# A change to a kernel

A Trainium2 kernel in raw Bass. Each change is traced through the code before it is run; then its result is given, and at the end why.

## The inputs

From the reference program:

~~~python
kernel_name = 'mk_seq_postln_d1_jaxref_r8_83fcb6'
~~~

The reference program's inputs, by name, type and shape:

~~~text
L0_attn_X: float32 [1, 2048, 256]
L0_attn_Wq: float32 [256, 256]
L0_attn_bq: float32 [256]
L0_attn_Wk: float32 [256, 256]
L0_attn_bk: float32 [256]
L0_attn_Wv: float32 [256, 256]
L0_attn_bv: float32 [256]
L0_attn_Wo: float32 [256, 256]
L0_attn_bo: float32 [256]
L0_ffn_w_gate: int8 [256, 1024]
L0_ffn_w_up: int8 [256, 1024]
L0_ffn_w_down: int8 [1024, 256]
L0_ffn_s_gate: float32 [1024]
L0_ffn_s_up: float32 [1024]
L0_ffn_s_down: float32 [256]
~~~

## The kernel

This version passes the check below. Parts that the changes do not touch are left out, as marked.

~~~python
import numpy as np
import concourse.bass as bass
from concourse import mybir
from contextlib import ExitStack
def layer_program(nc, X, Wq, bq, Wk, bk, Wv, bv, Wo, bo, w_gate, w_up, w_down, s_gate, s_up, s_down, out):
    f32, f32r, bf16 = mybir.dt.float32, mybir.dt.float32r, mybir.dt.bfloat16
    i8, i32 = mybir.dt.int8, mybir.dt.int32
    ALU = mybir.AluOpType
    ACT = mybir.ActivationFunctionType
    AXX = mybir.AxisListType.X
    MAX_ACROSS = bass.bass_isa.ReduceOp.max
    P = 128
    S, HID = X.shape[1], X.shape[2]
    NH = 16
    HD = HID // NH
    INTER = s_gate.shape[0]
    KO = HID // P
    TT = S // P
    CW = 512
    CH = S // CW
    TPC = TT // CH
    MT = INTER // P
    HPB = P // HD
    NQ = 4
    QUADS = NH // NQ
    STEPS = CH * QUADS
    UPS = TT
    UW = CW // HD
    SHIFT_ROWS = 2
    PROD = 1 + SHIFT_ROWS
    ROWS = PROD + 3 * HD
    HALF = 64
    VW = HD + 1
    NSLOT = 2
    SCALE = float(HD) ** -0.5
    SAFE = 40.0
    EPS = 1e-5
    with ExitStack() as ctx:
        arena_at = (nc.sbuf_base + 63) // 64 * 64
        place_at = [arena_at]
        def place(name, shape, dt, at=None):
            size = int(np.prod(shape[1:])) * {f32: 4, f32r: 4, i32: 4, bf16: 2, i8: 1}[dt]
            where = place_at[0] if at is None else at
            if at is None:
                place_at[0] += (size + 63) // 64 * 64
            return nc.alloc_sbuf_tensor_at(name, shape, dt, offset=where)
        def region(size):
            at = place_at[0]
            place_at[0] += size
            return at
        KB = 1024
# ... lines 52 to 62 left out
        sdown_b = place("sdown_b", [P, HID], f32)
# ... lines 64 to 76 left out
        stats = place("stats", [P, TT, 6], f32)
        mean_var = place("mean_var", [P, TT, 2], f32)
        var_eps = place("var_eps", [P, TPC], f32)
        rstd = place("rstd", [P, TT], f32)
        neg_mean = place("neg_mean", [P, TT], f32)
        warm = place("warm", [P, TPC], f32)
        minus_half = place("minus_half", [P, TPC], f32)
# ... lines 84 to 86 left out
        x_by = x_tok[:].rearrange("p (j c) n -> p j c n", c=CH)
        at_parts = region(32 * KB)
        k_part = [place(f"k_part{i}", [P, 2, S], f32r, at_parts + 16 * KB * i) for i in range(KO)]
        wd = place("wd", [P, MT, HID], f32r, at_parts + 16 * KB)
        r_tmp = place("r_tmp", [P, TPC, HID], f32, at_parts + 24 * KB)
        out_tmp = place("out_tmp", [P, TPC, HID], f32, at_parts + 28 * KB)
# ... lines 93 to 102 left out
        h_hi = place("h_hi", [P, MT, CW], f32r, at + 16 * KB)
        h_lo = place("h_lo", [P, MT, CW], f32r, at + 32 * KB)
# ... lines 105 to 114 left out
        at_dram = nc.dram_tensor("at_dram", [CH, HD, NH, VW, UW], f32).ap()
        ps = ctx.enter_context(nc.psum_tensor("ps", [P, 8, CW], f32))
        ACC = 6
        def sem(name):
            return ctx.enter_context(nc.semaphore(name))
# ... lines 120 to 171 left out
        ln1_sum = sem("ln1_sum")
# ... lines 173 to 178 left out
        yt_ready = sem("yt_ready")
        gate_up_psum = sem("gate_up_psum")
        gate_up_free = sem("gate_up_free")
        silu_done = sem("silu_done")
        h_hi_ready = sem("h_hi_ready")
        h_ready = sem("h_ready")
        down_psum = sem("down_psum")
        down_free = sem("down_free")
        ln2_sum = sem("ln2_sum")
        ln2_stat = sem("ln2_stat")
        ln2_gate = sem("ln2_gate")
        ln2_aggr = sem("ln2_aggr")
        ln2_var = sem("ln2_var")
        ln2_rstd = sem("ln2_rstd")
        ln2_ready = sem("ln2_ready")
        tail_sum = sem("tail_sum")
        tail_mean = sem("tail_mean")
        tail_scaled = sem("tail_scaled")
        stored = sem("stored")
        block = ctx.enter_context(nc.Block())
        x_view = X.rearrange("a (j d c u) n -> (a j) d u c n", d=CH, c=CH, u=UW)
        out_view = out.rearrange("a (j d c u) n -> (a c) d u j n", d=CH, c=CH, u=UW)
        FFN_BANK = 7
        SCALE_AT, WO_AT, TURN_AT = 7, 10, 13
        LAST = CH - 1
        QK = [(c, k) for c in range(CH) for k in (0, 2, 1, 3)]
        NQK = len(QK)
        QK_BANKS = 4
        X_BANK = 6
        WARM_BANK, WARM_BEFORE, WARM_BEHIND = 5, 24, 8
        V_BANK = [4, 5, 2, 3, 4, 5, 7, 6]
        NORM_BANK = [6, 7, 0, 1]
        LAST_SQUARES = NQK - 4
        QUERY = 16 * 2 * NQ
        SHIFT = 16 * NQ
        def loaded(s):
            return QUERY + (s // 2) * (QUERY + SHIFT)
        def keys_of(quad):
            return 16 * 2 * NQ * 2 if quad == 0 else 16 * (2 * NQ + 2)
        def part_of(c, k, part):
            if k < 2:
                return qy[:, c, k, part, :]
            return k_part[k - 2][:, part, c * CW:(c + 1) * CW]
        @block.sync
        def _(sp):
            def load_weight(i, w):
                sp.dma_start(w_raw[:, i, :].rearrange("p (k n) -> p k n", k=KO),
                             w.rearrange("(k p) n -> p k n", p=P)).then_inc(w_loaded[i], 16)
            def load_x(j):
                for d in range(CH):
                    sp.dma_start(x_tok[UW * d:UW * (d + 1), TPC * j:TPC * (j + 1), :], x_view[j, d]
                                 ).then_inc(x_loaded[j], 16)
            for d in range(2):
                sp.dma_start(x_tok[UW * d:UW * (d + 1), 0:TPC, :], x_view[0, d]).then_inc(x_loaded[0], 16)
            load_weight(1, Wk)
            load_x(1)
# ... lines 235 to 239 left out
            sp.dma_start(wo[:], Wo.rearrange("(k p) n -> p k n", p=P)).then_inc(w_loaded[3], 16)
            sp.dma_start(sdown_b[:], s_down.partition_broadcast(P)).then_inc(scales_loaded, 16)
            sp.dma_start(sgate_c[:], s_gate.rearrange("(k p) -> p k", p=P),
                         allow_slow_non_contiguous=True).then_inc(scales_loaded, 16)
# ... lines 244 to 257 left out
            def load_k(quad, hh, first=0, last=S):
                h, base = NQ * quad + hh, HALF * (hh % 2) + PROD
                row, ko = HD * (h % HPB), h // HPB
                dst, src = k_stack[quad].bitcast(f32), k_part[ko].bitcast(f32)
                sp.dma_start(dst[base:base + 2 * HD, hh // 2, first:last],
                             src[row:row + HD, 0:2, first:last]).then_inc(k_loaded[quad], 16)
                sp.dma_start(dst[base + 2 * HD:base + 3 * HD, hh // 2, first:last],
                             src[row:row + HD, 0, first:last]).then_inc(k_loaded[quad], 16)
# ... lines 266 to 273 left out
            def load_queries(s, slot, done):
                for hh in range(NQ):
                    load_q(s, slot, hh, done)
            def load_shift(s, slot, done):
                for hh in range(NQ):
                    at, row = HALF * (hh % 2) + 1, NQ * s + hh
                    sp.dma_start(q_slot[slot].bitcast(f32)[at:at + SHIFT_ROWS, hh // 2, :],
                                 shift.bitcast(f32)[row:row + 1, :, :]).then_inc(done, 16)
            def move_out(s):
                c = s // QUADS
                for hh in range(NQ):
                    sp.dma_start(at_dram[c, :, NQ * (s % QUADS) + hh, :, :].rearrange("r d u -> d r u"),
                                 attn_q[s % 2][32 * hh:32 * hh + VW, :, :]).then_inc(at_put[s % 2], 16)
            def move_in(c):
                for i in range(2):
                    sp.wait_ge(at_put[i], 16 * NQ * (QUADS // 2) * (c + 1))
                if c:
                    sp.wait_ge(wo_psum, 2 * c)
                for ko in range(KO):
                    sp.dma_start(at32[:, ko, :, :], at_dram[c, HPB * ko:HPB * (ko + 1), :, :, :]
                                 .rearrange("r h d u -> (r h) d u")).then_inc(at_moved, 16)
# ... lines 295 to 334 left out
                if s % QUADS == QUADS - 1:
                    move_in(s // QUADS)
            for c in range(LAST):
                sp.wait_ge(ln2_ready, c + 1)
                for d in range(CH):
                    sp.dma_start(out_view[c, d], out_tmp[UW * d:UW * (d + 1), :, :]).then_inc(stored, 16)
            for b in range(2):
                sp.wait_ge(ln2_ready, LAST + b + 1)
                sp.wait_ge(tail_scaled, b + 1)
                for d in range(2):
                    sp.dma_start(out_view[LAST, d, :, 2 * b:2 * b + 2, :], out_tmp[UW * d:UW * (d + 1), 2 * b:2 * b + 2, :]
                                 ).then_inc(stored, 16)
            sp.wait_ge(stored, 16 * CH * (LAST + 2))
        @block.gpsimd
        def _(pool):
            steps = [0]
            def then(instruction):
                steps[0] += 1
                instruction.then_inc(pool_step, 1)
                pool.wait_ge(pool_step, steps[0])
            then(nc.gpsimd.memset(ident[:], 0.0))
            nc.gpsimd.affine_select(out=ident[:], in_=ident[:], compare_op=ALU.not_equal, fill=1.0, base=0,
                                    pattern=[[-1, P]], channel_multiplier=1).then_inc(consts_ready, 1)
            then(nc.gpsimd.memset(head_sum[:], 1.0))
            then(nc.gpsimd.affine_select(out=head_sum[:], in_=head_sum[:], compare_op=ALU.is_ge, fill=0.0, base=0,
                                         pattern=[[-HD, 32]], channel_multiplier=1))
            nc.gpsimd.affine_select(out=head_sum[:], in_=head_sum[:], compare_op=ALU.is_ge, fill=0.0, base=HD - 1,
                                    pattern=[[HD, 32]], channel_multiplier=-1).then_inc(consts_ready, 1)
            nc.gpsimd.memset(minus_half[:], -0.5).then_inc(warm_ready, 1)
            pool.wait_ge(warm_ready, 1)
            for half in range(2):
                nc.gpsimd.memset(k_stack[0].bitcast(f32)[HALF * half:HALF * half + PROD, :, :], 1.0
                                 ).then_inc(ones_ready, 1)
                pool.wait_ge(ones_ready, half + 1)
            pool.wait_ge(w_ready, 3)
            nc.gpsimd.memset(v_all[:, :, :, HD:VW], 1.0).then_inc(v_ones, 1)
            for n in range(LAST_SQUARES):
                c, k = QK[n]
                part = part_of(c, k, 0).bitcast(f32)
                pool.wait_ge(hi_ready, n + 1)
                nc.gpsimd.tensor_tensor(squares[:, k, c * CW:(c + 1) * CW], part, part, ALU.mult
                                        ).then_inc(squares_pool, 1)
            pool.wait_ge(norms_ready, 3)
            nc.gpsimd.partition_all_reduce(norm_all[:], norm_qk[:], P, MAX_ACROSS).then_inc(norms_reduced, 1)
            pool.wait_ge(bo_loaded, 16)
            pool.wait_ge(xt_ready, 2 * CH)
            for t in range(0, TT, 2):
                nc.gpsimd.tensor_tensor(x_tok[:, t:t + 2, :], x_tok[:, t:t + 2, :],
                                        bo_b[:].unsqueeze(1).to_broadcast([P, 2, HID]), ALU.add
                                        ).then_inc(bo_added, 1)
            def ln1_power(c):
                pool.wait_ge(ln1_var, c + 1)
                nc.gpsimd.tensor_tensor(rstd[:, TPC * c:TPC * (c + 1)], var_eps[:], minus_half[:], ALU.pow
                                        ).then_inc(ln1_rstd, 1)
            pool.wait_ge(late_loaded, 16 * 3)
            for c in range(LAST):
                ln1_power(c)
            pool.wait_ge(scores_ready, 2 * UPS * (STEPS - QUADS + 1))
            nc.gpsimd.tensor_copy(wg[:], gate8[:].bitcast(i8)).then_inc(ffn_w_ready, 1)
            nc.gpsimd.tensor_copy(wu[:], up8[:].bitcast(i8)).then_inc(ffn_w_ready, 1)
            for quad in range(2, QUADS):
                pool.wait_ge(k_loaded[quad], keys_of(quad))
            nc.gpsimd.tensor_copy(wd[:], down8[:].bitcast(i8)).then_inc(ffn_w_ready, 1)
            ln1_power(LAST)
            for c in range(LAST):
                pool.wait_ge(ln2_var, c + 1)
                nc.gpsimd.tensor_tensor(rstd[:, 0:TPC], var_eps[:], minus_half[:], ALU.pow).then_inc(ln2_rstd, 1)
            pool.wait_ge(down_free, 2 * LAST + 1)
            nc.gpsimd.tensor_tensor(r_tmp[:, 0:2, :], r_tmp[:, 0:2, :], x_by[:, 0:2, LAST, :], ALU.add
                                    ).then_inc(tail_sum, 1)
            for b in range(2):
                pool.wait_ge(ln2_var, LAST + b + 1)
                nc.gpsimd.tensor_tensor(rstd[:, 2 * b:2 * b + 2], var_eps[:, 2 * b:2 * b + 2],
                                        minus_half[:, 0:2], ALU.pow).then_inc(ln2_rstd, 1)
        @block.scalar
        def _(act):
            for d in range(2, CH):
                act.dma_start(x_tok[UW * d:UW * (d + 1), 0:TPC, :], x_view[0, d]).then_inc(x_loaded[0], 16)
            act.dma_start(w_raw[:, 0, :].rearrange("p (k n) -> p k n", k=KO),
                          Wq.rearrange("(k p) n -> p k n", p=P)).then_inc(w_loaded[0], 16)
            act.dma_start(bq_c[:], bq.rearrange("(k p) -> p k", p=P),
                          allow_slow_non_contiguous=True).then_inc(bias_loaded, 16)
            act.dma_start(bk_c[:], bk.rearrange("(k p) -> p k", p=P),
                          allow_slow_non_contiguous=True).then_inc(bias_loaded, 16)
            act.wait_ge(warm_ready, 1)
            nc.scalar.activation(warm[:], minus_half[:], ACT.Exp).then_inc(warm_ready, 1)
            def hi_of_w(i):
                act.wait_ge(w_loaded[i], 16)
                nc.scalar.copy(w_hi[:, i, :, :], w_raw[:, i, :].rearrange("p (k n) -> p k n", k=KO)
                               ).then_inc(w_hi_ready, 1)
            def hi_of_x(c):
                for ko in range(KO):
                    t = KO * c + ko
                    act.wait_ge(xt_psum, t + 1)
                    nc.scalar.copy(xt_hi[:, ko, c * CW:(c + 1) * CW], ps[:, X_BANK + ko, :]
                                   ).then_inc(xt_hi_ready, 1)
# ... lines 431 to 434 left out
            for n, (c, k) in enumerate(QK):
                b_c = bq_c if k < 2 else bk_c
                if n == 0:
                    act.wait_ge(bias_loaded, 16 * 2)
                act.wait_ge(proj_psum, n + 1)
                nc.scalar.activation(part_of(c, k, 0), ps[:, n % QK_BANKS, :], ACT.Identity,
                                     bias=b_c[:, k % 2:k % 2 + 1]).then_inc(hi_ready, 1)
                if n >= LAST_SQUARES:
                    act.wait_ge(hi_ready, n + 1)
                    nc.scalar.activation(squares[:, k, c * CW:(c + 1) * CW], part_of(c, k, 0).bitcast(f32), ACT.Square
                                         ).then_inc(squares_act, 1)
                if n % 4 == 1 and c + 1 < CH:
                    hi_of_x(c + 1)
            act.wait_ge(v_psum, TT // 2)
            for g in range(2 * UPS * STEPS):
                u, p = g // 2, g % 2
                ring = g % 3
                act.wait_ge(scores_ready, g + 1)
                if p == 0 and u >= 3:
                    act.wait_ge(pv_done, u - 2)
                nc.scalar.activation(
                    probs[:, u % 3, 2 * p:2 * p + 2, :].rearrange("p a b -> p (a b)"),
                    ps[:, 2 * ring:2 * ring + 2, :].rearrange("p a b -> p (a b)"),
                    ACT.Exp, bias=0.0, scale=SCALE).then_inc(exp_done, 1)
            act.wait_ge(warm_ready, 2)
            nc.scalar.activation(warm[:], minus_half[:], ACT.Silu)
            act.wait_ge(scales_loaded, 16 * 3)
            def h_high(u):
                act.wait_ge(gate_up_free, u + 1)
                nc.scalar.copy(h_hi[:, u % MT, :], h32[:, u % 2, :]).then_inc(h_hi_ready, 1)
            for u in range(CH * MT):
                act.wait_ge(gate_up_psum, u + 1)
                if u >= 2:
                    act.wait_ge(gate_up_free, u - 1)
                nc.scalar.activation(sg[:, u % 2, :], ps[:, u % 2, :], ACT.Silu, scale=sgate_c[:, u % MT:u % MT + 1]
                                     ).then_inc(silu_done, 1)
                if u % MT:
                    h_high(u - 1)
                if u % MT == MT - 1:
                    h_high(u)
            act.wait_ge(stored, 16 * CH * LAST)
            for b in range(2):
                i = 2 * b
                act.wait_ge(tail_mean, b + 1)
                nc.scalar.activation(out_tmp[:, i, :], r_tmp[:, i, :], ACT.Identity, scale=rstd[:, i:i + 1],
                                     bias=neg_mean[:, i:i + 1]).then_inc(tail_scaled, 1)
                act.wait_ge(ln2_ready, LAST + b + 1)
                act.wait_ge(tail_scaled, b + 1)
                for d in range(2, CH):
                    act.dma_start(out_view[LAST, d, :, i:i + 2, :], out_tmp[UW * d:UW * (d + 1), i:i + 2, :]
                                  ).then_inc(stored, 16)
        @block.vector
        def _(dve):
            steps = [0]
            def then(instruction):
                steps[0] += 1
                instruction.then_inc(dve_step, 1)
                dve.wait_ge(dve_step, steps[0])
# ... lines 493 to 497 left out
            def lo_of_w(i):
                dve.wait_ge(w_hi_ready, i + 1)
                nc.vector.tensor_tensor(w_lo[:, i, :, :], w_raw[:, i, :].rearrange("p (k n) -> p k n", k=KO),
                                        w_hi[:, i, :, :].bitcast(f32), ALU.subtract).then_inc(w_ready, 1)
            def lo_of_x(c):
                for ko in range(KO):
                    dve.wait_ge(xt_hi_ready, KO * c + ko + 1)
                    nc.vector.tensor_tensor(xt_lo[:, ko, c * CW:(c + 1) * CW], ps[:, X_BANK + ko, :],
                                            xt_hi[:, ko, c * CW:(c + 1) * CW].bitcast(f32), ALU.subtract
                                            ).then_inc(xt_ready, 1)
# ... lines 508 to 525 left out
            def save_v(p):
                dve.wait_ge(v_psum, p + 1)
                nc.vector.tensor_tensor(
                    v_all[:, 2 * p:2 * p + 2, :, 0:HD],
                    ps[:, V_BANK[p], :].rearrange("p (t h d) -> p t h d", t=2, d=HD),
                    bv_b[:].rearrange("p (h d) -> p h d", d=HD).unsqueeze(1).to_broadcast([P, 2, NH, HD]),
                    ALU.add).then_inc(v_ready, 1)
# ... lines 533 to 540 left out
            def write_bound(slot):
                for half in range(2):
                    row = q_slot[slot][HALF * half:HALF * half + 1, :, :]
                    nc.vector.tensor_scalar(row, row.bitcast(f32), bound_neg[HALF * half:HALF * half + 1, 0:1], None,
                                            ALU.add).then_inc(bound_ready, 1)
# ... lines 546 to 553 left out
            with dve.If(need_exact > 0):
# ... lines 555 to 566 left out
                turned = ps[0:HALF, 0, :]
                nc.vector.tensor_scalar(shift[:, 0, :], turned, -1.0, None, ALU.mult).then_inc(gen_split, 1)
                dve.wait_ge(gen_split, 1)
                nc.vector.scalar_tensor_tensor(shift_rest[:], turned, -1.0, shift[:, 0, :].bitcast(f32), ALU.mult,
                                               ALU.subtract).then_inc(gen_split, 1)
                dve.wait_ge(gen_split, 2)
                nc.vector.tensor_copy(shift[:, 1, :], shift_rest[:]).then_inc(gen_split, 1)
            def save_attn(s):
                dve.wait_ge(pv_done, UPS * (s + 1))
                if s >= 2:
                    dve.wait_ge(at_put[s % 2], 16 * NQ * (s // 2))
                nc.vector.tensor_copy(attn_q[s % 2][:], ps[:, ACC, :].rearrange("p (u r) -> p r u", r=HD)
                                      ).then_inc(attn_saved, 1)
            def scale_attn(c):
                dve.wait_ge(at_moved, 16 * KO * (c + 1))
                nc.vector.reciprocal(den[:], at32[:, :, HD, :]).then_inc(den_ready, 1)
                dve.wait_ge(den_ready, c + 1)
                nc.vector.tensor_tensor(at32[:, :, 0:HD, :], at32[:, :, 0:HD, :],
                                        den[:].unsqueeze(2).to_broadcast([P, KO, HD, UW]), ALU.mult
                                        ).then_inc(attn_scaled, 1)
            def ln1_add(c, b):
                bank = FFN_BANK if c < LAST else 6 + b
                dve.wait_ge(wo_psum, 2 * c + b + 1)
                nc.vector.tensor_tensor(x_by[:, 2 * b:2 * b + 2, c, :], x_by[:, 2 * b:2 * b + 2, c, :],
                                        ps[:, bank, :].rearrange("p (a b) -> p a b", a=2), ALU.add
                                        ).then_inc(ln1_sum, 1)
            def ln1_stats(c):
                for j in range(TPC):
                    dve.wait_ge(ln1_sum, 2 * c + j // 2 + 1)
                    last = nc.vector.bn_stats(stats[:, TPC * c + j, :], x_by[:, j, c, :])
                then(last)
                for t in range(TPC * c, TPC * (c + 1)):
                    last = nc.vector.bn_aggr(mean_var[:, t, :], stats[:, t, :])
                then(last)
                if c:
                    dve.wait_ge(ln1_rstd, c)
                nc.vector.tensor_scalar(var_eps[:], mean_var[:, TPC * c:TPC * (c + 1), 1], EPS, None, ALU.add
                                        ).then_inc(ln1_var, 1)
            def ln1_scale(c):
                dve.wait_ge(ln1_rstd, c + 1)
                for j in range(TPC):
                    t = TPC * c + j
                    nc.vector.tensor_scalar(x_by[:, j, c, :], x_by[:, j, c, :], mean_var[:, t, 0:1], rstd[:, t:t + 1],
                                            ALU.subtract, ALU.mult).then_inc(ln1_ready, 1)
            def ln1_parts(c, ko):
                bank = FFN_BANK if c < LAST else 6 + ko
                dve.wait_ge(yt_psum, KO * c + ko + 1)
                nc.vector.tensor_copy(qy[:, c, ko, 0, :], ps[:, bank, :]).then_inc(yt_hi_ready, 1)
                dve.wait_ge(yt_hi_ready, KO * c + ko + 1)
                nc.vector.tensor_tensor(qy[:, c, ko, 1, :], ps[:, bank, :], qy[:, c, ko, 0, :].bitcast(f32), ALU.subtract
                                        ).then_inc(yt_ready, 1)
            dve.wait_ge(bo_added, TT // 2)
            for s in range(STEPS):
# ... lines 620 to 628 left out
                    ln1_parts(c, 0)
                    ln1_parts(c, 1)
            dve.wait_ge(scales_loaded, 16 * 3)
            def ln2_step(c, step):
                if step == 0:
                    for b in range(2):
                        dve.wait_ge(down_psum, c * TPC + 2 * b + 2)
                        nc.vector.tensor_tensor(r_tmp[:, 2 * b:2 * b + 2, :], ps[:, 4 + 2 * b:6 + 2 * b, 0:HID],
                                                sdown_b[:].unsqueeze(1).to_broadcast([P, 2, HID]), ALU.mult
                                                ).then_inc(down_free, 1)
                elif step == 1:
                    dve.wait_ge(down_free, 2 * c + 2)
                    nc.vector.tensor_tensor(r_tmp[:], r_tmp[:], x_by[:, :, c, :], ALU.add).then_inc(ln2_sum, 1)
                elif step == 2:
                    dve.wait_ge(ln2_sum, c + 1)
                    for i in range(TPC):
                        last = nc.vector.bn_stats(stats[:, i, :], r_tmp[:, i, :])
                    last.then_inc(ln2_stat, 1)
                elif step == 3:
                    dve.wait_ge(ln2_stat, c + 1)
                    for i in range(TPC):
                        last = nc.vector.bn_aggr(mean_var[:, i, :], stats[:, i, :])
                    last.then_inc(ln2_aggr, 1)
                    dve.wait_ge(ln2_aggr, c + 1)
                    nc.vector.tensor_scalar(var_eps[:], mean_var[:, 0:TPC, 1], EPS, None, ALU.add
                                            ).then_inc(ln2_var, 1)
                else:
                    dve.wait_ge(ln2_rstd, c + 1)
                    if c:
                        dve.wait_ge(stored, 16 * CH * c)
                    for i in range(TPC):
                        last = nc.vector.tensor_scalar(out_tmp[:, i, :], r_tmp[:, i, :], mean_var[:, i, 0:1],
                                                       rstd[:, i:i + 1], ALU.subtract, ALU.mult)
                    last.then_inc(ln2_ready, 1)
            def h_low(u):
                dve.wait_ge(h_hi_ready, u + 1)
                nc.vector.tensor_tensor(h_lo[:, u % MT, :], h32[:, u % 2, :], h_hi[:, u % MT, :].bitcast(f32),
                                        ALU.subtract).then_inc(h_ready, 1)
            for c in range(CH):
                for m in range(MT):
                    u = c * MT + m
                    if c and m < 5:
                        ln2_step(c - 1, m)
                    dve.wait_ge(silu_done, u + 1)
                    if u >= 2:
                        dve.wait_ge(h_ready, u - 1)
                    nc.vector.scalar_tensor_tensor(h32[:, u % 2, :], ps[:, 2 + u % 2, :], sup_c[:, m:m + 1],
                                                   sg[:, u % 2, :], ALU.mult, ALU.mult).then_inc(gate_up_free, 1)
                    if m:
                        h_low(u - 1)
                    if m == MT - 1:
                        h_low(u)
                    if u == SCALE_AT:
                        scale_attn(LAST)
                    if u == WO_AT - 1:
                        ln1_add(LAST, 0)
                        ln1_add(LAST, 1)
                        ln1_stats(LAST)
                    if u == WO_AT:
                        ln1_scale(LAST)
                    if u == TURN_AT - 1:
                        ln1_parts(LAST, 0)
                        ln1_parts(LAST, 1)
            def tail_scale_down(b):
                dve.wait_ge(down_psum, LAST * TPC + 2 * b + 2)
                nc.vector.tensor_tensor(r_tmp[:, 2 * b:2 * b + 2, :], ps[:, 4 + 2 * b:6 + 2 * b, 0:HID],
                                        sdown_b[:].unsqueeze(1).to_broadcast([P, 2, HID]), ALU.mult
                                        ).then_inc(down_free, 1)
            def tail_stats(b):
                for i in range(2 * b, 2 * b + 2):
                    last = nc.vector.bn_stats(stats[:, i, :], r_tmp[:, i, :])
                last.then_inc(ln2_stat, 1)
                dve.wait_ge(ln2_stat, LAST + b + 1)
                for i in range(2 * b, 2 * b + 2):
                    last = nc.vector.bn_aggr(mean_var[:, i, :], stats[:, i, :])
                last.then_inc(ln2_aggr, 1)
                dve.wait_ge(ln2_aggr, LAST + b + 1)
                nc.vector.tensor_scalar(var_eps[:, 2 * b:2 * b + 2], mean_var[:, 2 * b:2 * b + 2, 1], EPS, None,
                                        ALU.add).then_inc(ln2_var, 1)
            tail_scale_down(0)
            tail_scale_down(1)
            dve.wait_ge(down_free, 2 * CH)
            nc.vector.tensor_tensor(r_tmp[:, 2:4, :], r_tmp[:, 2:4, :], x_by[:, 2:4, LAST, :], ALU.add
                                    ).then_inc(ln2_sum, 1)
            dve.wait_ge(tail_sum, 1)
            tail_stats(0)
            dve.wait_ge(ln2_sum, CH)
            tail_stats(1)
            dve.wait_ge(stored, 16 * CH * LAST)
            for b in range(2):
                i = 2 * b
                dve.wait_ge(ln2_rstd, LAST + b + 1)
                nc.vector.scalar_tensor_tensor(neg_mean[:, i:i + 1], mean_var[:, i, 0:1], -1.0, rstd[:, i:i + 1],
                                               ALU.mult, ALU.mult).then_inc(tail_mean, 1)
                nc.vector.tensor_scalar(out_tmp[:, i + 1, :], r_tmp[:, i + 1, :], mean_var[:, i + 1, 0:1],
                                        rstd[:, i + 1:i + 2], ALU.subtract, ALU.mult).then_inc(ln2_ready, 1)
        @block.tensor
        def _(pe):
            def keep_busy(count):
                for _ in range(count):
                    nc.tensor.transpose(ps[:, WARM_BANK, 0:P], ident[:], ident[:])
# ... lines 730 to 742 left out
            keep_busy(WARM_BEHIND)
            def products(dst, hi_w, lo_w, hi_x, lo_x, first=False):
                terms = [(w, x, ko) for w, x in ((hi_w, hi_x), (hi_w, lo_x), (lo_w, hi_x)) for ko in range(KO)]
                for n, (w, x, ko) in enumerate(terms):
# ... lines 747 to 751 left out
            for n, (c, k) in enumerate(QK):
# ... lines 753 to 761 left out
                products(ps[:, n % QK_BANKS, :],
                         lambda ko: w_hi[:, i, ko, m * P:(m + 1) * P], lambda ko: w_lo[:, i, ko, m * P:(m + 1) * P],
                         lambda ko: xt_hi[:, ko, c * CW:(c + 1) * CW], lambda ko: xt_lo[:, ko, c * CW:(c + 1) * CW],
                         first=(n == 0)).then_inc(proj_psum, 1)
                if n % 4 == 1 and c + 1 < CH:
                    turn_x(c + 1)
# ... lines 768 to 865 left out
                                            probs[:, u % 3, hh, :], start=(kt == 0), stop=(kt == TT - 1))
                last.then_inc(pv_done, 1)
            def project_out(c, b):
                bank = FFN_BANK if c < LAST else 6 + b
                if b == 0:
                    pe.wait_ge(attn_scaled, c + 1)
                if c == 0 and b == 0:
                    pe.wait_ge(w_loaded[3], 16)
                if b == 0 and c == LAST:
                    pe.wait_ge(down_free, 2)
                if b == 0 and c:
                    pe.wait_ge(yt_ready, KO * c)
                if b == 1 and c < LAST:
                    pe.wait_ge(ln1_sum, 2 * c + 1)
                for half in range(2):
                    j = 2 * b + half
                    for ko in range(KO):
                        last = nc.tensor.matmul(ps[:, bank, half * HID:(half + 1) * HID],
                                                at32[:, ko, CH * j:CH * (j + 1), :].rearrange("p d u -> p (d u)"),
                                                wo[:, ko, :], start=(ko == 0), stop=(ko == KO - 1))
                last.then_inc(wo_psum, 1)
            def turn_y(c, ko):
                bank = FFN_BANK if c < LAST else 6 + ko
                if ko == 0:
                    pe.wait_ge(ln1_ready, TPC * (c + 1))
                elif c < LAST:
                    pe.wait_ge(yt_ready, KO * c + 1)
                for j in range(TPC):
                    last = nc.tensor.transpose(ps[:, bank, j * P:(j + 1) * P], x_by[:, j, c, ko * P:(ko + 1) * P],
                                               ident[:])
                last.then_inc(yt_psum, 1)
            UNITS = UPS * STEPS
# ... lines 898 to 911 left out
            def down(u):
                c, m = u // MT, u % MT
                pe.wait_ge(h_ready, u + 1)
                if u == 0:
                    pe.wait_ge(attn_saved, STEPS)
                if m == 0 and c == 1:
                    pe.wait_ge(yt_ready, KO * CH)
                if m == 0 and c >= 2:
                    pe.wait_ge(down_free, 2 * c)
                for i in range(TPC):
                    for j, h in enumerate((h_hi, h_lo)):
                        last = nc.tensor.matmul(ps[:, 4 + i, 0:HID], h[:, m, i * P:(i + 1) * P], wd[:, m, :],
                                                start=(m == 0 and j == 0), stop=(m == MT - 1 and j == 1))
                    if m == MT - 1:
                        last.then_inc(down_psum, 1)
            for u in range(CH * MT):
                c, m = u // MT, u % MT
                if u == WO_AT:
                    project_out(LAST, 0)
                    project_out(LAST, 1)
                if u == TURN_AT:
                    turn_y(LAST, 0)
                    turn_y(LAST, 1)
                if m == 0 and c < LAST:
                    pe.wait_ge(yt_ready, KO * (c + 1))
                if u >= 2:
                    pe.wait_ge(gate_up_free, u - 1)
                for w, bank in ((wg, u % 2), (wu, 2 + u % 2)):
                    for ko in range(KO):
                        for part in range(2):
                            last = nc.tensor.matmul(ps[:, bank, :], w[:, ko, m * P:(m + 1) * P], qy[:, c, ko, part, :],
                                                    start=(ko == 0 and part == 0), stop=(ko == KO - 1 and part == 1))
                last.then_inc(gate_up_psum, 1)
                if m == MT - 1:
                    for b in range(c * MT, (c + 1) * MT):
                        down(b)
_INS = ['L0_attn_X', 'L0_attn_Wq', 'L0_attn_bq', 'L0_attn_Wk', 'L0_attn_bk', 'L0_attn_Wv', 'L0_attn_bv', 'L0_attn_Wo',
        'L0_attn_bo', 'L0_ffn_w_gate', 'L0_ffn_w_up', 'L0_ffn_w_down', 'L0_ffn_s_gate', 'L0_ffn_s_up', 'L0_ffn_s_down']
def kernel(**inputs):
    import concourse.bacc as _bacc
    from concourse.bass_utils import run_bass_kernel_spmd as _run
    nc = _bacc.Bacc("TRN2", target_bir_lowering=False, num_devices=1)
    arrays, args = {}, []
    for name in _INS:
        a = np.ascontiguousarray(inputs[name])
        if a.dtype == np.int8:
            a = a.view(np.int32)
        arrays[f"in_{name}"] = a
        args.append(nc.dram_tensor(f"in_{name}", a.shape, mybir.dt.from_np(a.dtype), kind="ExternalInput").ap())
    shape = np.shape(inputs['L0_attn_X'])
    args.append(nc.dram_tensor("out_0", shape, mybir.dt.float32, kind="ExternalOutput").ap())
    layer_program(nc, *args)
    r = _run(nc, [arrays], core_ids=[0])
    return r.results[0]["out_0"]
~~~

## The check

Each version is built for the chip and then run in the instruction-level simulator with its race detector on. The run must end, and the outputs must be finite and agree with the reference within bounds. A version can fail by a data race, a semaphore race, a deadlock, NaN or inf, wrong values, a read of memory that it has not written, or a refusal by the build. The simulator fills memory that was never written with NaN and refuses most reads of bytes that still belong to an earlier tile.

## Change 1, to the kernel above

~~~diff
--- before.py
+++ after.py
@@ -191,16 +191,21 @@
         ln2_var = sem("ln2_var")
         ln2_rstd = sem("ln2_rstd")
         ln2_ready = sem("ln2_ready")
+        tail_scaled = sem("tail_scaled")
         tail_sum = sem("tail_sum")
-        tail_mean = sem("tail_mean")
-        tail_scaled = sem("tail_scaled")
+        tail_stat = sem("tail_stat")
+        tail_aggr = sem("tail_aggr")
+        tail_var = sem("tail_var")
+        tail_rstd = sem("tail_rstd")
+        tail_ready = sem("tail_ready")
         stored = sem("stored")
         block = ctx.enter_context(nc.Block())
         x_view = X.rearrange("a (j d c u) n -> (a j) d u c n", d=CH, c=CH, u=UW)
         out_view = out.rearrange("a (j d c u) n -> (a c) d u j n", d=CH, c=CH, u=UW)
         FFN_BANK = 7
-        SCALE_AT, WO_AT, TURN_AT = 7, 10, 13
         LAST = CH - 1
+        def late_bank(c, i, first):
+            return FFN_BANK if c < LAST else first + 2 * i
         QK = [(c, k) for c in range(CH) for k in (0, 2, 1, 3)]
         NQK = len(QK)
         QK_BANKS = 4
@@ -335,16 +340,14 @@
                 if s % QUADS == QUADS - 1:
                     move_in(s // QUADS)
             for c in range(LAST):
-                sp.wait_ge(ln2_ready, c + 1)
+                sp.wait_ge(ln2_ready, 2 * c + 2)
                 for d in range(CH):
                     sp.dma_start(out_view[c, d], out_tmp[UW * d:UW * (d + 1), :, :]).then_inc(stored, 16)
-            for b in range(2):
-                sp.wait_ge(ln2_ready, LAST + b + 1)
-                sp.wait_ge(tail_scaled, b + 1)
+            for i in range(TPC):
+                sp.wait_ge(tail_ready, i + 1)
                 for d in range(2):
-                    sp.dma_start(out_view[LAST, d, :, 2 * b:2 * b + 2, :], out_tmp[UW * d:UW * (d + 1), 2 * b:2 * b + 2, :]
-                                 ).then_inc(stored, 16)
-            sp.wait_ge(stored, 16 * CH * (LAST + 2))
+                    sp.dma_start(out_view[LAST, d, :, i, :], out_tmp[UW * d:UW * (d + 1), i, :]).then_inc(stored, 16)
+            sp.wait_ge(stored, 16 * CH * (LAST + TPC))
         @block.gpsimd
         def _(pool):
             steps = [0]
@@ -395,17 +398,17 @@
             for quad in range(2, QUADS):
                 pool.wait_ge(k_loaded[quad], keys_of(quad))
             nc.gpsimd.tensor_copy(wd[:], down8[:].bitcast(i8)).then_inc(ffn_w_ready, 1)
-            ln1_power(LAST)
             for c in range(LAST):
+                pool.wait_ge(down_free, 2 * c + 2)
+                nc.gpsimd.tensor_tensor(r_tmp[:], r_tmp[:], x_by[:, :, c, :], ALU.add).then_inc(ln2_sum, 1)
                 pool.wait_ge(ln2_var, c + 1)
                 nc.gpsimd.tensor_tensor(rstd[:, 0:TPC], var_eps[:], minus_half[:], ALU.pow).then_inc(ln2_rstd, 1)
-            pool.wait_ge(down_free, 2 * LAST + 1)
-            nc.gpsimd.tensor_tensor(r_tmp[:, 0:2, :], r_tmp[:, 0:2, :], x_by[:, 0:2, LAST, :], ALU.add
-                                    ).then_inc(tail_sum, 1)
-            for b in range(2):
-                pool.wait_ge(ln2_var, LAST + b + 1)
-                nc.gpsimd.tensor_tensor(rstd[:, 2 * b:2 * b + 2], var_eps[:, 2 * b:2 * b + 2],
-                                        minus_half[:, 0:2], ALU.pow).then_inc(ln2_rstd, 1)
+                if c == 0:
+                    ln1_power(LAST)
+            for i in range(TPC):
+                pool.wait_ge(tail_var, i + 1)
+                nc.gpsimd.tensor_tensor(rstd[:, i:i + 1], var_eps[:, i:i + 1], minus_half[:, 0:1], ALU.pow
+                                        ).then_inc(tail_rstd, 1)
         @block.scalar
         def _(act):
             for d in range(2, CH):
@@ -472,17 +475,10 @@
                     h_high(u - 1)
                 if u % MT == MT - 1:
                     h_high(u)
-            act.wait_ge(stored, 16 * CH * LAST)
-            for b in range(2):
-                i = 2 * b
-                act.wait_ge(tail_mean, b + 1)
-                nc.scalar.activation(out_tmp[:, i, :], r_tmp[:, i, :], ACT.Identity, scale=rstd[:, i:i + 1],
-                                     bias=neg_mean[:, i:i + 1]).then_inc(tail_scaled, 1)
-                act.wait_ge(ln2_ready, LAST + b + 1)
-                act.wait_ge(tail_scaled, b + 1)
+            for i in range(TPC):
+                act.wait_ge(tail_ready, i + 1)
                 for d in range(2, CH):
-                    act.dma_start(out_view[LAST, d, :, i:i + 2, :], out_tmp[UW * d:UW * (d + 1), i:i + 2, :]
-                                  ).then_inc(stored, 16)
+                    act.dma_start(out_view[LAST, d, :, i, :], out_tmp[UW * d:UW * (d + 1), i, :]).then_inc(stored, 16)
         @block.vector
         def _(dve):
             steps = [0]
@@ -585,7 +581,7 @@
                                         den[:].unsqueeze(2).to_broadcast([P, KO, HD, UW]), ALU.mult
                                         ).then_inc(attn_scaled, 1)
             def ln1_add(c, b):
-                bank = FFN_BANK if c < LAST else 6 + b
+                bank = late_bank(c, b, 1)
                 dve.wait_ge(wo_psum, 2 * c + b + 1)
                 nc.vector.tensor_tensor(x_by[:, 2 * b:2 * b + 2, c, :], x_by[:, 2 * b:2 * b + 2, c, :],
                                         ps[:, bank, :].rearrange("p (a b) -> p a b", a=2), ALU.add
@@ -609,7 +605,7 @@
                     nc.vector.tensor_scalar(x_by[:, j, c, :], x_by[:, j, c, :], mean_var[:, t, 0:1], rstd[:, t:t + 1],
                                             ALU.subtract, ALU.mult).then_inc(ln1_ready, 1)
             def ln1_parts(c, ko):
-                bank = FFN_BANK if c < LAST else 6 + ko
+                bank = late_bank(c, ko, 0)
                 dve.wait_ge(yt_psum, KO * c + ko + 1)
                 nc.vector.tensor_copy(qy[:, c, ko, 0, :], ps[:, bank, :]).then_inc(yt_hi_ready, 1)
                 dve.wait_ge(yt_hi_ready, KO * c + ko + 1)
@@ -629,37 +625,32 @@
                     ln1_parts(c, 0)
                     ln1_parts(c, 1)
             dve.wait_ge(scales_loaded, 16 * 3)
-            def ln2_step(c, step):
-                if step == 0:
-                    for b in range(2):
-                        dve.wait_ge(down_psum, c * TPC + 2 * b + 2)
-                        nc.vector.tensor_tensor(r_tmp[:, 2 * b:2 * b + 2, :], ps[:, 4 + 2 * b:6 + 2 * b, 0:HID],
-                                                sdown_b[:].unsqueeze(1).to_broadcast([P, 2, HID]), ALU.mult
-                                                ).then_inc(down_free, 1)
-                elif step == 1:
-                    dve.wait_ge(down_free, 2 * c + 2)
-                    nc.vector.tensor_tensor(r_tmp[:], r_tmp[:], x_by[:, :, c, :], ALU.add).then_inc(ln2_sum, 1)
-                elif step == 2:
-                    dve.wait_ge(ln2_sum, c + 1)
-                    for i in range(TPC):
-                        last = nc.vector.bn_stats(stats[:, i, :], r_tmp[:, i, :])
-                    last.then_inc(ln2_stat, 1)
-                elif step == 3:
-                    dve.wait_ge(ln2_stat, c + 1)
-                    for i in range(TPC):
-                        last = nc.vector.bn_aggr(mean_var[:, i, :], stats[:, i, :])
-                    last.then_inc(ln2_aggr, 1)
-                    dve.wait_ge(ln2_aggr, c + 1)
-                    nc.vector.tensor_scalar(var_eps[:], mean_var[:, 0:TPC, 1], EPS, None, ALU.add
-                                            ).then_inc(ln2_var, 1)
-                else:
-                    dve.wait_ge(ln2_rstd, c + 1)
-                    if c:
-                        dve.wait_ge(stored, 16 * CH * c)
-                    for i in range(TPC):
-                        last = nc.vector.tensor_scalar(out_tmp[:, i, :], r_tmp[:, i, :], mean_var[:, i, 0:1],
-                                                       rstd[:, i:i + 1], ALU.subtract, ALU.mult)
-                    last.then_inc(ln2_ready, 1)
+            def scale_down(c):
+                for b in range(2):
+                    dve.wait_ge(down_psum, c * TPC + 2 * b + 2)
+                    nc.vector.tensor_tensor(r_tmp[:, 2 * b:2 * b + 2, :], ps[:, 4 + 2 * b:6 + 2 * b, 0:HID],
+                                            sdown_b[:].unsqueeze(1).to_broadcast([P, 2, HID]), ALU.mult
+                                            ).then_inc(down_free, 1)
+            def ln2_stats(c, b):
+                dve.wait_ge(ln2_sum, c + 1)
+                for i in range(2 * b, 2 * b + 2):
+                    last = nc.vector.bn_stats(stats[:, i, :], r_tmp[:, i, :])
+                last.then_inc(ln2_stat, 1)
+            def ln2_variance(c):
+                dve.wait_ge(ln2_stat, 2 * c + 2)
+                for i in range(TPC):
+                    last = nc.vector.bn_aggr(mean_var[:, i, :], stats[:, i, :])
+                last.then_inc(ln2_aggr, 1)
+                dve.wait_ge(ln2_aggr, c + 1)
+                nc.vector.tensor_scalar(var_eps[:], mean_var[:, 0:TPC, 1], EPS, None, ALU.add).then_inc(ln2_var, 1)
+            def ln2_scale(c, b):
+                dve.wait_ge(ln2_rstd, c + 1)
+                if c and b == 0:
+                    dve.wait_ge(stored, 16 * CH * c)
+                for i in range(2 * b, 2 * b + 2):
+                    last = nc.vector.tensor_scalar(out_tmp[:, i, :], r_tmp[:, i, :], mean_var[:, i, 0:1],
+                                                   rstd[:, i:i + 1], ALU.subtract, ALU.mult)
+                last.then_inc(ln2_ready, 1)
             def h_low(u):
                 dve.wait_ge(h_hi_ready, u + 1)
                 nc.vector.tensor_tensor(h_lo[:, u % MT, :], h32[:, u % 2, :], h_hi[:, u % MT, :].bitcast(f32),
@@ -667,8 +658,11 @@
             for c in range(CH):
                 for m in range(MT):
                     u = c * MT + m
-                    if c and m < 5:
-                        ln2_step(c - 1, m)
+                    if c and m == 0:
+                        scale_down(c - 1)
+                    if c == 1 and m == 0:
+                        ln1_add(LAST, 0)
+                        ln1_add(LAST, 1)
                     dve.wait_ge(silu_done, u + 1)
                     if u >= 2:
                         dve.wait_ge(h_ready, u - 1)
@@ -678,50 +672,44 @@
                         h_low(u - 1)
                     if m == MT - 1:
                         h_low(u)
-                    if u == SCALE_AT:
-                        scale_attn(LAST)
-                    if u == WO_AT - 1:
-                        ln1_add(LAST, 0)
-                        ln1_add(LAST, 1)
-                        ln1_stats(LAST)
-                    if u == WO_AT:
-                        ln1_scale(LAST)
-                    if u == TURN_AT - 1:
-                        ln1_parts(LAST, 0)
-                        ln1_parts(LAST, 1)
-            def tail_scale_down(b):
-                dve.wait_ge(down_psum, LAST * TPC + 2 * b + 2)
-                nc.vector.tensor_tensor(r_tmp[:, 2 * b:2 * b + 2, :], ps[:, 4 + 2 * b:6 + 2 * b, 0:HID],
-                                        sdown_b[:].unsqueeze(1).to_broadcast([P, 2, HID]), ALU.mult
-                                        ).then_inc(down_free, 1)
-            def tail_stats(b):
-                for i in range(2 * b, 2 * b + 2):
-                    last = nc.vector.bn_stats(stats[:, i, :], r_tmp[:, i, :])
-                last.then_inc(ln2_stat, 1)
-                dve.wait_ge(ln2_stat, LAST + b + 1)
-                for i in range(2 * b, 2 * b + 2):
-                    last = nc.vector.bn_aggr(mean_var[:, i, :], stats[:, i, :])
-                last.then_inc(ln2_aggr, 1)
-                dve.wait_ge(ln2_aggr, LAST + b + 1)
-                nc.vector.tensor_scalar(var_eps[:, 2 * b:2 * b + 2], mean_var[:, 2 * b:2 * b + 2, 1], EPS, None,
-                                        ALU.add).then_inc(ln2_var, 1)
-            tail_scale_down(0)
-            tail_scale_down(1)
-            dve.wait_ge(down_free, 2 * CH)
-            nc.vector.tensor_tensor(r_tmp[:, 2:4, :], r_tmp[:, 2:4, :], x_by[:, 2:4, LAST, :], ALU.add
-                                    ).then_inc(ln2_sum, 1)
-            dve.wait_ge(tail_sum, 1)
+                    if c and m in (2, 3):
+                        ln2_stats(c - 1, m - 2)
+                    if c and m == 4:
+                        ln2_variance(c - 1)
+                    if c and m in (5, 6):
+                        ln2_scale(c - 1, m - 5)
+                if c == 0:
+                    scale_attn(LAST)
+                if c == 1:
+                    ln1_stats(LAST)
+                    ln1_scale(LAST)
+                if c == 2:
+                    ln1_parts(LAST, 0)
+                    ln1_parts(LAST, 1)
+            def tail_stats(i):
+                dve.wait_ge(down_psum, LAST * TPC + i + 1)
+                nc.vector.tensor_tensor(r_tmp[:, i, :], ps[:, 4 + i, 0:HID], sdown_b[:], ALU.mult
+                                        ).then_inc(tail_scaled, 1)
+                dve.wait_ge(tail_scaled, i + 1)
+                nc.vector.tensor_tensor(r_tmp[:, i, :], r_tmp[:, i, :], x_by[:, i, LAST, :], ALU.add
+                                        ).then_inc(tail_sum, 1)
+                dve.wait_ge(tail_sum, i + 1)
+                nc.vector.bn_stats(stats[:, i, :], r_tmp[:, i, :]).then_inc(tail_stat, 1)
+                dve.wait_ge(tail_stat, i + 1)
+                nc.vector.bn_aggr(mean_var[:, i, :], stats[:, i, :]).then_inc(tail_aggr, 1)
+                dve.wait_ge(tail_aggr, i + 1)
+                nc.vector.tensor_scalar(var_eps[:, i:i + 1], mean_var[:, i, 1:2], EPS, None, ALU.add
+                                        ).then_inc(tail_var, 1)
+            def tail_norm(i):
+                dve.wait_ge(tail_rstd, i + 1)
+                nc.vector.tensor_scalar(out_tmp[:, i, :], r_tmp[:, i, :], mean_var[:, i, 0:1], rstd[:, i:i + 1],
+                                        ALU.subtract, ALU.mult).then_inc(tail_ready, 1)
             tail_stats(0)
-            dve.wait_ge(ln2_sum, CH)
-            tail_stats(1)
             dve.wait_ge(stored, 16 * CH * LAST)
-            for b in range(2):
-                i = 2 * b
-                dve.wait_ge(ln2_rstd, LAST + b + 1)
-                nc.vector.scalar_tensor_tensor(neg_mean[:, i:i + 1], mean_var[:, i, 0:1], -1.0, rstd[:, i:i + 1],
-                                               ALU.mult, ALU.mult).then_inc(tail_mean, 1)
-                nc.vector.tensor_scalar(out_tmp[:, i + 1, :], r_tmp[:, i + 1, :], mean_var[:, i + 1, 0:1],
-                                        rstd[:, i + 1:i + 2], ALU.subtract, ALU.mult).then_inc(ln2_ready, 1)
+            for i in range(1, TPC):
+                tail_stats(i)
+                tail_norm(i - 1)
+            tail_norm(TPC - 1)
         @block.tensor
         def _(pe):
             def keep_busy(count):
@@ -866,13 +854,13 @@
                                             probs[:, u % 3, hh, :], start=(kt == 0), stop=(kt == TT - 1))
                 last.then_inc(pv_done, 1)
             def project_out(c, b):
-                bank = FFN_BANK if c < LAST else 6 + b
+                bank = late_bank(c, b, 1)
                 if b == 0:
                     pe.wait_ge(attn_scaled, c + 1)
                 if c == 0 and b == 0:
                     pe.wait_ge(w_loaded[3], 16)
                 if b == 0 and c == LAST:
-                    pe.wait_ge(down_free, 2)
+                    pe.wait_ge(gate_up_free, MT)
                 if b == 0 and c:
                     pe.wait_ge(yt_ready, KO * c)
                 if b == 1 and c < LAST:
@@ -885,7 +873,9 @@
                                                 wo[:, ko, :], start=(ko == 0), stop=(ko == KO - 1))
                 last.then_inc(wo_psum, 1)
             def turn_y(c, ko):
-                bank = FFN_BANK if c < LAST else 6 + ko
+                bank = late_bank(c, ko, 0)
+                if ko == 0 and c == LAST:
+                    pe.wait_ge(gate_up_free, 3 * MT - 1)
                 if ko == 0:
                     pe.wait_ge(ln1_ready, TPC * (c + 1))
                 elif c < LAST:
@@ -914,24 +904,26 @@
                 pe.wait_ge(h_ready, u + 1)
                 if u == 0:
                     pe.wait_ge(attn_saved, STEPS)
-                if m == 0 and c == 1:
-                    pe.wait_ge(yt_ready, KO * CH)
-                if m == 0 and c >= 2:
+                if m == 0 and c:
                     pe.wait_ge(down_free, 2 * c)
                 for i in range(TPC):
-                    for j, h in enumerate((h_hi, h_lo)):
-                        last = nc.tensor.matmul(ps[:, 4 + i, 0:HID], h[:, m, i * P:(i + 1) * P], wd[:, m, :],
-                                                start=(m == 0 and j == 0), stop=(m == MT - 1 and j == 1))
+                    last = down_tile(m, i)
                     if m == MT - 1:
                         last.then_inc(down_psum, 1)
+            def down_tile(m, i):
+                for j, h in enumerate((h_hi, h_lo)):
+                    last = nc.tensor.matmul(ps[:, 4 + i, 0:HID], h[:, m, i * P:(i + 1) * P], wd[:, m, :],
+                                            start=(m == 0 and j == 0), stop=(m == MT - 1 and j == 1))
+                return last
             for u in range(CH * MT):
                 c, m = u // MT, u % MT
-                if u == WO_AT:
+                if u == MT:
                     project_out(LAST, 0)
                     project_out(LAST, 1)
-                if u == TURN_AT:
-                    turn_y(LAST, 0)
-                    turn_y(LAST, 1)
+                if u == MT + 1:
+                    pe.wait_ge(ln1_sum, 2 * CH)
+                if m == 0 and c == LAST:
+                    pe.wait_ge(yt_ready, KO * CH)
                 if m == 0 and c < LAST:
                     pe.wait_ge(yt_ready, KO * (c + 1))
                 if u >= 2:
@@ -942,9 +934,18 @@
                             last = nc.tensor.matmul(ps[:, bank, :], w[:, ko, m * P:(m + 1) * P], qy[:, c, ko, part, :],
                                                     start=(ko == 0 and part == 0), stop=(ko == KO - 1 and part == 1))
                 last.then_inc(gate_up_psum, 1)
-                if m == MT - 1:
+                if m == MT - 1 and c == LAST - 1:
+                    turn_y(LAST, 0)
+                    turn_y(LAST, 1)
+                if m == MT - 1 and c < LAST:
                     for b in range(c * MT, (c + 1) * MT):
                         down(b)
+            pe.wait_ge(h_ready, CH * MT)
+            pe.wait_ge(down_free, 2 * LAST)
+            for i in range(TPC):
+                for m in range(MT):
+                    last = down_tile(m, i)
+                last.then_inc(down_psum, 1)
 _INS = ['L0_attn_X', 'L0_attn_Wq', 'L0_attn_bq', 'L0_attn_Wk', 'L0_attn_bk', 'L0_attn_Wv', 'L0_attn_bv', 'L0_attn_Wo',
         'L0_attn_bo', 'L0_ffn_w_gate', 'L0_ffn_w_up', 'L0_ffn_w_down', 'L0_ffn_s_gate', 'L0_ffn_s_up', 'L0_ffn_s_down']
 def kernel(**inputs):
~~~

### Trace

1. The diff in order.
 - Semaphores: `tail_mean` goes; `tail_stat`, `tail_aggr`, `tail_var`, `tail_rstd`, `tail_ready` arrive. `late_bank` replaces the fixed late banks.
 - SP: stores wait `ln2_ready` 2c+2, and the last chunk is stored per `i`.
 - Pool: takes over the LN2 residual add, moves `ln1_power(LAST)`, and does a per-column tail power.
 - ACT: loses the tail normalisation, keeps DMAs for d = 2, 3.
 - DVE: LN2 is split into `scale_down`, `ln2_stats`, `ln2_variance`, `ln2_scale`; LAST's attention work moves to chunk edges; the tail is per tile.
 - PE: `project_out(LAST)` moves to u = MT, `turn_y(LAST)` to the end of chunk 2, and the last `down` becomes i-outer.

2. Sizes. `k < 2` with `KO` tiles gives KO = 2, HID = 256, HD = 16, UW = 32. x_tok's `UW * d` rows fill 128, so CH = 4, TPC = 4, LAST = 3, TT = 16. `wd` spans 8 KB at 1 KB per m, so MT = 8. No buffer grows. Four semaphores are added net; the full count lies partly in omitted lines, but the growth is small.

3. Does `project_out(LAST, b)` overwrite live gate/up data? `late_bank(3, b, 1)` gives banks 1 and 3. Unit 7 used gate bank 1 and up bank 3. PE executes `pe.wait_ge(gate_up_free, MT)` = 8, met only by the unit 7 multiply, which itself waited `silu_done` 8. Both readers are finished. Unit 8 then writes banks 0 and 2, disjoint from what `ln1_add` reads. Unit 9 would write 1 and 3, and `if u == MT + 1: pe.wait_ge(ln1_sum, 2 * CH)` waits for 8, which is both LAST adds. The two halves in each bank run one after the other, so the second `start` clears bits of a finished sum only.

4. Can that region deadlock? PE after unit 7 runs down(0..7), needing `h_ready` 8, given by DVE's `h_low(7)` within m = 7. DVE then runs `scale_attn(LAST)`, whose `at_moved` 128 comes from `move_in(3)`, which needs `wo_psum` 6 from chunks 0 to 2. DVE enters c = 1, m = 0: `scale_down(0)` waits `down_psum` 2 and 4, already behind PE's program point before `project_out`. Next `ln1_add(3, 0)` and `(3, 1)` wait `wo_psum` 7 and 8, which PE gives once `attn_scaled` is 4. Only then does unit 8's multiply come. No cycle forms.

5. Are banks 4 to 7 guarded without the old `yt_ready` wait in down(8)? LAST no longer uses 6 or 7. Down(8) waits `down_free` 2, both `scale_down(0)` reads. Down(16) waits 4. The last group waits `down_free` 2*LAST = 6, given at c = 3, m = 0. Down(0) keeps its earlier guards.

6. `turn_y(LAST, ko)` uses banks 0 and 2 after unit 23's matmuls into 1 and 3. The last users of 0 and 2 are unit 22. `pe.wait_ge(gate_up_free, 3 * MT - 1)` waits 23, the increment of unit 22; the silu of 22 precedes it. `ln1_ready` 16 comes from `ln1_scale(LAST)` after DVE's chunk 1. DVE reads with `ln1_parts` after chunk 2, waiting `yt_psum` 7 and 8, and gives `yt_ready` 8. PE waits `yt_ready` KO*CH = 8 before unit 24 touches bank 0 or reads `qy[:, 3]`. Between these, PE's down(16..23) needs `h_ready` 24, which DVE gave before `ln1_parts`. This ends without a hang.

7. Pool order against `var_eps`. Pool: add(0), `ln2_var` 1, pow into `rstd[:, 0:4]`, then `ln1_power(3)` waiting `ln1_var` 4. DVE in chunk 1: stats after m = 2 and 3, variance after m = 4 (`ln2_var` 1), scale after m = 5 and 6 waiting `ln2_rstd` 1, then `ln1_stats(3)` overwrites `var_eps`. Pool's read of the old values is done by that wait. `ln1_scale(3)` waits `ln1_rstd` 4, so the write of `var_eps` after m = 4 in chunk 2 is also safe. DVE never needs `ln1_rstd` 4 before giving `ln2_var` 1.

8. Pool's in-place add on `r_tmp`. It waits `down_free` 2c+2: 2, 4, 6, covering both scale_down halves. Both `ln2_stats` calls wait `ln2_sum` c+1. The next `scale_down` on DVE follows `ln2_scale` in DVE's queue, a strict FIFO by the Trainium skill's "TensorE: Matmul & The Clock Gate". `x_by[:, :, c, :]` was finished by `ln1_scale(c)` and is never rewritten. While Pool reads chunk 0, `ln1_add` may write chunk LAST. Is that an overlap? The view is `(j c)`, token tile 4j + c, so tiles 0, 4, 8, 12 against 3, 7, 11, 15 share no byte. Pool touches only SBUF.

9. LN2 counts: `ln2_stat` rises twice per chunk, waits 2c+2 match. `ln2_aggr` once, wait c+1. `ln2_ready` twice; SP waits 2, 4, 6. `ln2_scale(c, 0)` waits `stored` 64c, exactly all DMAs then issued, so no partial mixture meets it. For c = 0 `out_tmp` has no pending store.

10. Are `h_hi` and `h_lo` overwritten before `down` reads them? `h_high(8)` waits `gate_up_free` 9, which derives from unit 8's matmuls, issued behind down(0..7) on PE; the Trainium skill's "TensorE: Matmul & The Clock Gate" says MATMULs complete in program order. The same holds at 16 and 24. The last group waits `h_ready` 32 and nothing writes afterwards.

11. Tail. PE's i-outer loop gives `down_psum` 13, 14, 15, 16; `tail_stats(i)` waits 12+i+1. DVE reads bank 4+i while PE fills bank 5+i; different banks. Add, bn_stats, bn_aggr and EPS each wait their own semaphore at i+1, which answers the same-engine read-after-write warning of the skill's "VectorE: DVE Perf Modes". `mean_var[:, i, 1:2]` and `var_eps[:, i:i + 1]` are both [128, 1].

12. Tail rstd: Pool waits `tail_var` i+1 and writes column i; DVE's last use of the old column is `ln2_scale(2)`, earlier in its queue. `tail_norm(i)` waits `tail_rstd` i+1. The tail reads of `var_eps` by Pool and DVE's next write use different columns. Could `tail_norm(0)` clobber chunk 2's store? `dve.wait_ge(stored, 192)` precedes it, and 12 DMAs of 16 make exactly 192; tail DMAs cannot add before `tail_ready` 1.

13. Stores: `out_view[LAST, d, :, i, :]` is [32, 256], matching `out_tmp[32d:32d+32, i, :]`. SP sends d = 0, 1 and ACT d = 2, 3. Total 12 + 16 = 28 DMAs = 448 = 16*4*(3+4). Removed ACT writes to `out_tmp` take their own `stored` wait with them, and no printed wait on `tail_mean` or on `down_free` above 6 survives.

14. Left out: load_keys, load_q, norms, prob_times_v, products, project_v, scores, turn_x. They are unchanged, and nothing printed moves their work.

15. Weighing: no open fault. The riskiest new access is the LAST projection and turn in the gate/up banks; `gate_up_free` MT and 3*MT-1 close the entry, and `ln1_sum` 8 and `yt_ready` 8 close the exit. The version is expected to end with correct output.

Verdict before the run: it passes the check (chance of passing: 91 in 100).

### Result

The version passed the check. It also gave the right result on a Trainium2 chip.

## Why change 1 passed

A near version deadlocked:

~~~text
DeadlockException: Deadlock detected!
simulate(): machine quiescent with 48 timeline(s) still parked — deadlock:
  core 0 I-1363: parked on SemWait { wait: SyncWait { sync_type: semaphore, id: 151, ant_name: Some("scores_ready"), wait_mode: sem_ge_imm, wait_value: Some(203), wait_reg: None }, receive_overhead_ns: 4 }
  core 0 I-2650: parked on SemWait { wait: SyncWait { sync_type: semaphore, id: 168, ant_name: Some("yt_psum"), wait_mode: sem_ge_imm, wait_value: Some(1), wait_reg: None }, receive_overhead_ns: 7 }
[cut]
~~~

From that version to this one:

~~~diff
--- before.py
+++ after.py
@@ -875,8 +875,8 @@
             def turn_y(c, ko):
                 bank = late_bank(c, ko, 0)
+                if ko == 0 and c == LAST:
+                    pe.wait_ge(gate_up_free, 3 * MT - 1)
                 if ko == 0:
                     pe.wait_ge(ln1_ready, TPC * (c + 1))
-                if ko == 0 and c == LAST:
-                    pe.wait_ge(gate_up_free, 3 * MT - 1)
                 elif c < LAST:
                     pe.wait_ge(yt_ready, KO * c + 1)
~~~

The pass holds because `turn_y` keeps `elif c < LAST:` attached to `if ko == 0:`. The inserted `if ko == 0 and c == LAST:` with `pe.wait_ge(gate_up_free, 3 * MT - 1)` stands ahead of that pair. So `turn_y(0, 0)` waits only for `ln1_ready` 4, transposes and raises `yt_psum` to 1. `turn_y(0, 1)` then waits for `yt_ready` 1.

In the near version the new `if` stood between the two, and the `elif` bound to it. For c = 0, ko = 0 that condition is false and `c < LAST` is true, so PE also waits `yt_ready >= 1` before its first transpose. Only `ln1_parts(0, 0)` raises `yt_ready` first, and it begins with `yt_psum >= 1`. That is a cycle.

The message shows I-2650 parked on `yt_psum` 1, which is the wait of `ln1_parts(0, 0)`. I-1363, parked on `scores_ready` 203, is ACT's softmax loop, likely starved because PE stopped issuing scores. The message is cut before any PE wait, so PE's end of the cycle is likely, read from the code. The deciding rule is from the code: a wait must not need an increment that follows the waiter's own later signal.

The moved LAST work holds through `gate_up_free` 8 and 23, `ln1_sum` 8 and `yt_ready` 8.

The trace in hindsight. The forecast was right. Steps 3 to 6 decided it: the bank reuse and the order of PE and DVE at the chunk edges recount correctly (banks 1 and 3, then 0 and 2; waits 8, 8, 23, 8). The gap is in step 6, which follows `turn_y` only for LAST. The branch structure for chunks 0 to 2, where the near version hung, was never walked, though the edit touches that `if`/`elif`. Step 14 rests on left-out lines (`scores` and others). The result settles its doubt about the unseen semaphore count of step 2, and the chip run agrees with the bank guards of steps 3, 5 and 6.

To carry over. When a wait for one special case is added to a helper shared by all chunks, re-pair every `elif` with its `if` and walk the first chunk with ko = 0, checking that the waiter does not need an increment that its own signal must precede.
